# A change to a kernel

A Trainium2 kernel in raw Bass for eight cores. Each change is traced through the code before it is run; then its result is given, and at the end why.

## The inputs

From the reference program:

~~~python
kernel_name = 'mk_sandwich_d1_jaxref_1024_7984d3'
~~~

The reference program's inputs, by name, type and shape, before any split over the cores:

~~~text
L0_attn_hidden_state: float32 [32, 2048, 1024]
L0_attn_Wq: float32 [1024, 1024]
L0_attn_bq: float32 [1024]
L0_attn_Wk: float32 [1024, 1024]
L0_attn_bk: float32 [1024]
L0_attn_Wv: float32 [1024, 1024]
L0_attn_bv: float32 [1024]
L0_attn_Wo: float32 [1024, 1024]
L0_attn_bo: float32 [1024]
L0_ffn_W_r: float32 [1024, 1024]
L0_ffn_W_k: float32 [1024, 1024]
L0_ffn_W_v: float32 [1024, 1024]
L0_ffn_mu_r: float32 [1024]
L0_ffn_mu_k: float32 [1024]
~~~

## The kernel

This version passes the check below. Parts that the changes do not touch are left out, as marked.

~~~python
import numpy as np
import ml_dtypes
import concourse.bass as bass
import concourse.mybir as mybir
from concourse.bass_utils import run_bass_kernel_spmd
from contextlib import ExitStack
F32 = mybir.dt.float32
BF16 = mybir.dt.bfloat16
FP16 = mybir.dt.float16
AF = mybir.ActivationFunctionType
ALU = mybir.AluOpType
D = 1024
S = 2048
BS = 512
NB = S // BS
NSEQ = 4
NIT = NSEQ * NB
EPS = 1e-5
PITCH = 528
PAIRS = [0, 4, 1, 5, 2, 6, 3, 7]
WNAMES = ["wv", "wq", "wk", "wo", "wr", "wk2", "wv2"]
NCH = 5
CH = 2048
def slots_of(it):
    return [0, 1, 2, 4] if it % NB == 0 else [0, 1, 2, 3, 4]
def has(b):
    return 0 <= b < NIT
def build_core():
    nc = bass.Bass("TRN2", target_bir_lowering=False, dynamic_dma_scratch_size=1024)
    st = ExitStack()
    xin = nc.dram_tensor("x", [NSEQ * S, D], F32, kind="ExternalInput").ap()
    out = nc.dram_tensor("out", [NSEQ * S, D], F32, kind="ExternalOutput").ap()
    wdram = {n: nc.dram_tensor(n, [128, 8 * D], F32, kind="ExternalInput").ap() for n in WNAMES}
    cst_d = nc.dram_tensor("cst", [128, 40], F32, kind="ExternalInput").ap()
    bo_d = nc.dram_tensor("bo", [1, D], F32, kind="ExternalInput").ap()
    cos_d = nc.dram_tensor("cosd", [4, 128, S], F32, kind="ExternalInput").ap()
    sin_d = nc.dram_tensor("sind", [4, 128, S], F32, kind="ExternalInput").ap()
    tri_d = nc.dram_tensor("trid", [128, 256], BF16, kind="ExternalInput").ap()
    wbf = {n: nc.dram_tensor(n + "_bf", [128, 8 * D], BF16).ap() for n in ("wv", "wq", "wk", "wr", "wk2")}
    sb = lambda name, shape, dtype: st.enter_context(nc.sbuf_tensor(name, shape, dtype))
    ring = sb("ring", [128, NCH * CH], BF16)
    res = sb("res", [128, 8 * CH], BF16)
    qT = sb("qT", [128, 8 * BS], BF16)
    kT = [sb("kT%d" % i, [128, 8 * BS], BF16) for i in range(2)]
    vx = [sb("vx%d" % i, [128, 4 * 1040], BF16) for i in range(2)]
    P = [sb("P%d" % i, [128, 5120], BF16) for i in range(2)]
    aT = sb("aT", [128, 8 * BS], BF16)
    h2T = sb("h2T", [128, 8 * PITCH], BF16)
# ... lines 49 to 61 left out
    sinb = [sb("sinb%d" % i, [128, BS], F32)[:, :] for i in range(2)] + [P[1][:, 8 * BS:10 * BS].bitcast(F32)]
    um = [oa[i // 2][:, BS * (i % 2):BS * (i % 2 + 1)] for i in range(4)]
    bob = sb("bob", [128, D], F32)
    tri = sb("tri", [128, 256], BF16)
    cst = sb("csts", [128, 40], F32)
    bqs, bks, bvs, murs, muks = [cst[:, 8 * i:8 * i + 8] for i in range(5)]
    bvb = sb("bvb", [128, 8], BF16)
    small = sb("small", [128, 16 + 2 + 8 + 16 * 16], F32)
    omr, omk, neg4, mhalf = small[:, 0:8], small[:, 8:16], small[:, 16:17], small[:, 17:18]
    rc = [small[:, 18 + 4 * i:22 + 4 * i] for i in range(2)]
    lns = {}
    for k in range(4):
        for i in range(4):
            o = 26 + 16 * (4 * k + i)
            lns["xwyf"[k], i] = (small[:, o:o + 12], small[:, o + 12:o + 14], small[:, o + 14:o + 15],
                                 small[:, o + 15:o + 16])
    ps = lambda name, cols: st.enter_context(nc.psum_tensor(name, [128, cols], F32))
    sS = [ps("sA", 2 * BS), ps("sB", 2 * BS)]
    av = [ps("av0", BS), ps("av1", BS)]
    pj = [ps("pj0", BS), ps("pj1", BS)]
    sem = lambda name: st.enter_context(nc.semaphore(name))
    m_v, m_qk, m_sc, m_av = sem("m_v"), sem("m_qk"), sem("m_sc"), sem("m_av")
    m_r, m_k, m_f, m_wo, m_bf = sem("m_r"), sem("m_k"), sem("m_f"), sem("m_wo"), sem("m_bf")
    v_init, v_cst, v_bob = sem("v_init"), sem("v_cst"), sem("v_bob")
    v_rope, v_mask, v_rc, v_ao = sem("v_rope"), sem("v_mask"), sem("v_rc"), sem("v_ao")
    v_ka, v_fe, v_out, v_we = sem("v_ka"), sem("v_fe"), sem("v_out"), sem("v_we")
    v_hx, v_mix = sem("v_hx"), sem("v_mix")
    v_st = {k: sem("v_st_" + k) for k in "xwyf"}
    v_mv = {k: sem("v_mv_" + k) for k in "xwyf"}
    a_cast, a_v, a_exp, a_tanh, a_rel = sem("a_cast"), sem("a_v"), sem("a_exp"), sem("a_tanh"), sem("a_rel")
    a_on, a_hy, a_fn = sem("a_on"), sem("a_hy"), sem("a_fn")
    g_ve = {k: sem("g_ve_" + k) for k in "xwyf"}
    g_rs = {k: sem("g_rs_" + k) for k in "xwyf"}
    g_nm = {k: sem("g_nm_" + k) for k in "wyf"}
    g_rope, g_y, g_u, g_col, g_cast = sem("g_rope"), sem("g_y"), sem("g_u"), sem("g_col"), sem("g_cast")
    two = lambda name: [sem("%s%d" % (name, i)) for i in range(2)]
    d_cst, d_tri, d_bob = sem("d_cst"), sem("d_tri"), sem("d_bob")
    d_ring = [sem("d_ring%d" % i) for i in range(NCH)]
    d_stg = [sem("d_stg%d" % i) for i in range(6)]
    d_lat = [sem("d_lat%d" % i) for i in range(3)]
    d_wst, d_wlt = sem("d_wst"), two("d_wlt")
    d_x, d_x0, d_hf, d_hx, d_ax = two("d_x"), two("d_x0"), two("d_hf"), two("d_hx"), two("d_ax")
    d_cs = [sem("d_cs%d" % i) for i in range(3)]
    d_yo = two("d_yo")
    def view(t, off, dims):
        full = t[:, :]
        return bass.AP(full.tensor, off, [[full.shape[1], 128]] + dims)
    SC0 = [8 * sum(len(slots_of(i)) for i in range(it)) for it in range(NIT + 1)]
    def n_qk(it, p, wi, half):
        return 16 * it + 4 * p + 2 * wi + half + 1
    def n_rope(it, p, wi, half, q2):
        return 32 * it + 8 * p + 4 * wi + 2 * half + q2 + 1
    def n_ropeg(it, p, wi, q2):
        return 16 * it + 4 * p + 2 * wi + q2 + 1
    def n_sc(it, r, k):
        return SC0[it] + len(slots_of(it)) * r + k + 1
    def n_av(it, r, hd):
        return 16 * it + 2 * r + hd + 1
    def n_wo(it, j):
        return 8 * it + j + 1
    def n_mix(b, m):
        return 16 * b + m + 1
    def n_t(b, j):
        return 4 * b + j + 1
    def n_8(b, c):
        return 8 * b + c + 1
    def n_x(b, j, residual):
        if residual:
            before = 1 + 4 * b + (2 if b + 1 < NIT else 0)
        else:
            before = 0 if b == 0 else 1 + 4 * (b - 1)
        return 16 * (before + j // 2 + 1)
    def n_two(b, j):
        return 16 * (2 * b + j // 2 + 1)
    CS = [0, 1, 2, 0]
    def n_cs(b, p):
        return 32 * (2 * b + (2 if p == 3 else 1)) if CS[p] == 0 else 32 * (b + 1)
    NAMES = ["r%d" % i for i in range(8)] + ["v3"] + ["%s%d" % (w, p) for p in range(4) for w in "qk"]
    POINT = {n: i for i, n in enumerate(NAMES)}
    def at(it, name):
        return len(NAMES) * it + POINT[name]
    FIRST = [("wv", c) for c in range(4)] + [(n, c) for c in range(4) for n in ("wq", "wk")]
    LATE = [(n, c) for n in ("wo", "wk2", "wr", "wv2") for c in range(4)]
    uses, given, load_at = [], [], []
    def use(name, b, c, point):
        if has(b) and not (b == 0 and name in ("wq", "wk")):
            i = len(uses)
            first = at(0, "r0")
            if i > 0:
                first = max(first, load_at[i - 1])
            if i >= NCH:
                first = max(first, given[i - NCH])
            if b == 0 and (name, c) in LATE:
                first = max(first, at(0, "r%d" % (LATE.index((name, c)) // 2)))
            uses.append((name, b, c))
            given.append(point)
            load_at.append(first)
    for it in range(-1, NIT + 1):
# ... lines 160 to 162 left out
            use("wk2", it - 1, c, at(it, "r1" if c < 2 else "r2"))
        for c in range(4):
            use("wr", it - 1, c, at(it, "r3" if c < 2 else "r7"))
        for c in (0, 1):
            use("wv", it + 1, c, at(it, "v3"))
        for p in range(4):
            use("wq", it + 1, p, at(it, "q%d" % p))
            use("wk", it + 1, p, at(it, "k%d" % p))
    place = {u: i for i, u in enumerate(uses)}
    def chunk(name, b, c):
        if name in ("wo", "wv2"):
            return res, CH * (c + (4 if name == "wv2" else 0))
        if b == 0 and name in ("wq", "wk"):
            return res, CH * (2 * c + (1 if name == "wk" else 0))
        return ring, CH * (place[name, b, c] % NCH)
    def given_by(i):
        n, b, c = uses[i]
        if n == "wv":
            return m_v, n_8(b, 3 if c < 2 else 7)
        if n in ("wq", "wk"):
            return m_qk, n_qk(b, c, 0 if n == "wq" else 1, 1)
        if n == "wr":
            return m_r, n_8(b, 3 if c < 2 else 7)
        return m_k, n_8(b, 2 * c + 1)
    def stage(t):
        return t[:, 0:2 * CH].bitcast(F32)
    STAGE = [yb[:, 0:2 * D], yb[:, 2 * D:4 * D], stage(kact), stage(xr), stage(xk), stage(aT)]
    LSTAGE = [stage(xr), stage(xk), stage(tr)]
    def first_place(i):
        return ring[:, CH * i:CH * (i + 1)] if i < 4 else res[:, CH * (i - 4):CH * (i - 3)]
    def late_place(j):
        if j < 4:
            return res[:, CH * j:CH * (j + 1)]
        if j >= 12:
            return res[:, CH * (j - 8):CH * (j - 7)]
        return kact[:, CH * (j % 2):CH * (j % 2 + 1)]
    def load_weights(e, point):
        for i in range(4, len(uses)):
            if load_at[i] != point:
                continue
            n, b, c = uses[i]
            if b == 0 and (n, c) in LATE:
                j = LATE.index((n, c))
                e.wait_ge(d_wlt[j % 2], 16 * (j // 2 - 1))
            elif b == 1:
                e.wait_ge(d_wst, 16 * 12)
            dm = e.dma_start(out=ring[:, CH * (i % NCH):CH * (i % NCH + 1)], in_=wbf[n][:, CH * c:CH * (c + 1)])
            if i >= NCH:
                s, v = given_by(i - NCH)
                dm._wait_ge(s, v)
            dm.then_inc(d_ring[i % NCH], 16)
    def program_sync(e):
        def load_first(i):
            n, c = FIRST[i]
            dm = e.dma_start(out=STAGE[i % 6], in_=wdram[n][:, CH * c:CH * (c + 1)])
            if i >= 6:
                dm._wait_ge(a_cast, i - 5)
            dm.then_inc(d_stg[i % 6], 16)
        def store_first(i):
            n, c = FIRST[i]
            e.dma_start(out=wbf[n][:, CH * c:CH * (c + 1)], in_=first_place(i))._wait_ge(a_cast, i + 1).then_inc(d_wst, 16)
        def load_late(j):
            n, c = LATE[j]
            dm = e.dma_start(out=LSTAGE[j % 3], in_=wdram[n][:, CH * c:CH * (c + 1)])
            if j < 3:
                dm._wait_ge(a_cast, 12)
            else:
                dm._wait_ge(g_cast, j - 2)
            dm.then_inc(d_lat[j % 3], 16)
        def store_late(j):
            n, c = LATE[j]
            if 4 <= j < 12:
                e.dma_start(out=wbf[n][:, CH * c:CH * (c + 1)], in_=late_place(j))._wait_ge(
                    g_cast, j + 1).then_inc(d_wlt[j % 2], 16)
        def load_x(b, j, residual):
            sl = j % 2
            src = xin[BS * b + 128 * j:BS * b + 128 * (j + 1), :]
            if b == 0 and j >= 2 and not residual:
                e.dma_start(out=oa[sl][:, :], in_=src).then_inc(d_x0[sl], 16)
                return
            dm = e.dma_start(out=xs[sl][:, :], in_=src)
            if residual:
                if j >= 2:
                    dm._wait_ge(g_y, n_t(b, j - 2))
                elif has(b + 1):
                    dm._wait_ge(v_hx, n_t(b + 1, j + 2))
                else:
                    dm._wait_ge(g_y, n_t(b - 1, j + 2))
            elif j >= 2:
                dm._wait_ge(v_hx, n_t(b, j - 2))
            elif b == 1:
                dm._wait_ge(v_hx, n_t(0, j))
            elif b > 1:
                dm._wait_ge(g_y, n_t(b - 2, j + 2))
            dm.then_inc(d_x[sl], 16)
        def load_cs(b, p):
            if not has(b):
                return
            sl, n = CS[p], b % NB
            if p == 3:
                e.wait_ge(v_rope, n_rope(b, 0, 1, 1, 1))
            elif b > 0:
                if p == 2:
                    e.wait_ge(m_av, n_av(b - 1, 7, 1))
                else:
                    e.wait_ge(v_rope, n_rope(b - 1, 3 if p == 0 else 1, 1, 1, 1))
            e.dma_start(out=cosb[sl], in_=cos_d[p, :, n * BS:(n + 1) * BS]).then_inc(d_cs[sl], 16)
            e.dma_start(out=sinb[sl], in_=sin_d[p, :, n * BS:(n + 1) * BS]).then_inc(d_cs[sl], 16)
        def put_hfm(b, j):
            sl = j % 2
            if b > 0:
                e.wait_ge(m_v, n_8(b - 1, 7))
            e.dma_start_transpose(view(hfm, 128 * j, [[BS, 8], [1, 128]]), ht[sl][:, :])._wait_ge(
                v_hx, n_t(b, j)).then_inc(d_hf[sl], 16)
        def put_ao(it, r):
            if it > 0:
                e.wait_ge(m_wo, n_wo(it - 1, 7))
            e.dma_start_transpose(view(aT, BS * PAIRS[r], [[128, 4], [1, 128]]), ao[r % 2][:, :])._wait_ge(
                v_ao, n_av(it, r, 1)).then_inc(d_ax[r % 2], 16)
        def put_out(b, tj):
            e.dma_start(out=out[BS * b + 128 * tj:BS * b + 128 * (tj + 1), :], in_=y[tj])._wait_ge(
                v_out, n_t(b, tj)).then_inc(d_yo[tj % 2], 16)
        def put_h2(it, tj):
            sl = tj % 2
            if it > 0:
                e.wait_ge(g_col, it)
            e.dma_start_transpose(view(h2T, 16 + 128 * tj, [[PITCH, 8], [1, 128]]), ht[sl][:, :])._wait_ge(
                a_hy, n_t(it, tj)).then_inc(d_hx[sl], 16)
        e.dma_start(out=cst[:, :], in_=cst_d[:, :]).then_inc(d_cst, 16)
        for j in range(4):
# ... lines 293 to 313 left out
        load_x(1, 1, False)
        e.dma_start(out=bob[:, :], in_=bass.AP(bo_d.tensor, 0, [[0, 128], [1, D]])).then_inc(d_bob, 16)
        for j in range(3):
            load_late(j)
        for i in range(12):
            store_first(i)
        for it in range(NIT + 1):
            att, nxt, fin = has(it), has(it + 1), has(it - 1)
            for r in range(8):
                if r == 0 and it > 0 and nxt:
                    load_x(it + 1, 0, False)
                    load_x(it + 1, 1, False)
                if fin and r >= 6:
                    put_out(it - 1, r - 6)
                if nxt and 2 <= r <= 5:
                    put_hfm(it + 1, r - 2)
                    if r < 4:
                        load_x(it + 1, r, False)
                if att and r in (4, 5):
                    load_x(it, r - 4, True)
# ... lines 334 to 340 left out
                if att and r > 0:
                    put_ao(it, r - 1)
                load_weights(e, at(it, "r%d" % r))
            if att:
                put_ao(it, 7)
            load_cs(it + 1, 2)
            if fin:
                put_out(it - 1, 2)
                put_out(it - 1, 3)
            if att:
                load_x(it, 2, True)
                load_x(it, 3, True)
                put_h2(it, 0)
            load_cs(it + 1, 3)
            if att:
                for tj in range(1, 4):
                    put_h2(it, tj)
        for sl in range(2):
            e.wait_ge(d_yo[sl], n_two(NIT - 1, 3))
    def program_tensor(e):
        def need(name, b, c):
            if b == 0 and (name, c) in FIRST:
                e.wait_ge(a_cast, FIRST.index((name, c)) + 1)
            elif name == "wo":
                if b == 0:
                    e.wait_ge(g_cast, c + 1)
            elif name == "wv2":
                if b == 0:
                    e.wait_ge(g_cast, 12 + c + 1)
            else:
                i = place[name, b, c]
                e.wait_ge(d_ring[i % NCH], 16 * (i // NCH if i % NCH < 4 else i // NCH + 1))
        def v_first(it, g):
            if g == 0:
                need("wv", it, 0)
                need("wv", it, 1)
            e.wait_ge(d_hf[g % 2], n_two(it, g))
            if it > 0 and g % 2 == 0:
                e.wait_ge(a_exp, SC0[it])
# ... lines 380 to 416 left out
        def qk_step(it, p, wi):
            if has(it):
                qk_group(it, p, wi, 0)
                qk_group(it, p, wi, 1)
        def scores(it, r, k):
# ... lines 422 to 424 left out
            if k == 0:
                e.wait_ge(g_rope, n_ropeg(it, md % 4, 1, md // 4))
            if i < 2:
                e.wait_ge(v_rope, n_rope(it, 3, i, 1, 1))
# ... lines 429 to 461 left out
        def k_group(b, dk, part):
            if part == 0:
                if dk % 2 == 0:
                    need("wk2", b, dk // 2)
                if dk == 0:
                    e.wait_ge(v_mix, n_mix(b, 7))
                if dk >= 2:
                    e.wait_ge(a_rel, n_8(b, dk - 2))
# ... lines 470 to 480 left out
        def r_group(b, g, part):
            hh, tj = g // 4, g % 4
            if part == 0:
# ... lines 484 to 486 left out
                if g == 0:
                    e.wait_ge(v_mix, n_mix(b, 15))
                if g < 2:
                    e.wait_ge(a_rel, n_8(b, 6 + g))
# ... lines 491 to 542 left out
        def fold_group(hh):
            need("wo", 0, 2 * hh)
            need("wo", 0, 2 * hh + 1)
            e.wait_ge(v_cst, 3)
            e.wait_ge(a_v, n_8(0, 6 + hh))
            for md in range(8):
                t, w = chunk("wo", 0, 2 * hh + md // 4)
                w = w + BS * (md % 4)
                m = e.matmul(pj[hh][:, :], view(bvb, md, [[0, 128]]), t[:, w:w + BS], start=md == 0, stop=md == 7)
            m.then_inc(m_bf, 1)
# ... lines 553 to 557 left out
        for it in range(NIT + 1):
# ... lines 559 to 616 left out
    def program_vector(e):
        e.memset(mhalf, -0.5).then_inc(v_init, 1)
        e.memset(neg4, -4.0).then_inc(v_init, 1)
        e.memset(view(h2T, 15, [[PITCH, 8], [1, 1]]), 0.0).then_inc(v_init, 1)
        for b in range(2):
            e.memset(view(vx[b], 64, [[65, 64], [1, 1]]), 1.0).then_inc(v_init, 1)
        e.wait_ge(d_cst, 16)
        e.tensor_scalar(omr, murs, -1.0, 1.0, ALU.mult, ALU.add).then_inc(v_cst, 1)
        e.tensor_scalar(omk, muks, -1.0, 1.0, ALU.mult, ALU.add).then_inc(v_cst, 1)
        e.tensor_copy(bvb[:, :], bvs).then_inc(v_cst, 1)
        def stats(k, b, j, src):
            stt, mv, rs, nm = lns[k, j]
            e.bn_stats(stt[:, 0:6], src[:, 0:BS])
            e.bn_stats(stt[:, 6:12], src[:, BS:D]).then_inc(v_st[k], 1)
            e.bn_aggr(mv[:, :], stt[:, :])._wait_ge(v_st[k], n_t(b, j)).then_inc(v_mv[k], 1)
        def stats_x(b, j):
            if b == 0 and j >= 2:
                e.wait_ge(d_x0[j % 2], 16)
                stats("x", b, j, oa[j % 2])
            else:
                e.wait_ge(d_x[j % 2], n_x(b, j, False))
                stats("x", b, j, xs[j % 2])
        def stats_w(it, tj):
            e.wait_ge(v_we, n_wo(it, 4 + tj))
            stats("w", it, tj, y[tj])
        def stats_y(it, tj):
            e.wait_ge(g_y, n_t(it, tj))
            stats("y", it, tj, y[tj])
        def stats_f(b, tj):
            e.wait_ge(v_fe, n_8(b, 2 * tj + 1))
            stats("f", b, tj, oa[tj % 2])
        def norm_x(b, j):
            stt, mv, rs, nm = lns["x", j]
            src = oa[j % 2] if b == 0 and j >= 2 else xs[j % 2]
            if j >= 2:
                e.wait_ge(d_hf[j % 2], n_two(b, j - 2))
            elif b > 1:
                e.wait_ge(d_hx[j % 2], n_two(b - 2, j + 2))
            elif b == 1:
                e.wait_ge(d_hf[j % 2], n_two(0, j + 2))
            e.tensor_scalar(ht[j % 2][:, :], src[:, :], mv[:, 0:1], rs[:, :], ALU.subtract, ALU.mult)._wait_ge(
                g_rs["x"], n_t(b, j)).then_inc(v_hx, 1)
        def final(b, tj):
            e.tensor_tensor(y[tj], oa[tj % 2][:, :], y[tj], ALU.add)._wait_ge(a_fn, n_t(b, tj)).then_inc(v_out, 1)
        def rope(it, p, wi):
            if not has(it):
                return
            for half in range(2):
# ... lines 665 to 671 left out
                for q2 in range(2):
                    o = 2 * q2 + half
                    i = e.scalar_tensor_tensor(rsc[wi][:, BS * o:BS * (o + 1)], src, bias, tabs[q2], ALU.add, ALU.mult)
                    if half == 0 and (it > 0 or p > 0):
                        i._wait_ge(g_rope, n_ropeg(it, p, wi, q2) - 4)
                    i.then_inc(v_rope, 1)
        def mask(it, r, k):
# ... lines 679 to 690 left out
            else:
# ... lines 692 to 697 left out
                done = n_sc(it, r, ns - 1)
            e.tensor_tensor(a, a, m, ALU.mult)._wait_ge(a_exp, done).then_inc(v_mask, 1)
        def rc_wide(hd):
            return view(small, 18 + 4 * hd, [[1, 4], [0, 64]])
        def norm_av(it, r, hd):
            e.reciprocal(rc[hd].rearrange("p (a b) -> p a b", b=1), view(av[hd], 64, [[65, 4], [1, 1]]))._wait_ge(
                m_av, n_av(it, r, hd)).then_inc(v_rc, 1)
            if hd == 0 and (it > 0 or r >= 2):
                e.wait_ge(d_ax[r % 2], 16 * (4 * it + r // 2))
            e.tensor_tensor(view(ao[r % 2], 64 * hd, [[128, 4], [1, 64]]), view(av[hd], 0, [[65, 4], [1, 64]]),
                            rc_wide(hd), ALU.mult)._wait_ge(v_rc, n_av(it, r, hd)).then_inc(v_ao, 1)
        def square(b, dk):
            k = kact[:, BS * dk:BS * (dk + 1)]
            e.tensor_tensor(k, k, k, ALU.mult)._wait_ge(a_rel, n_8(b, dk)).then_inc(v_ka, 1)
        def gate(b, g):
            tj, hh, sl = g // 2, g % 2, (g // 2) % 2
            if hh == 0 and tj >= 2:
                e.wait_ge(v_out, n_t(b, tj - 2))
            e.wait_ge(a_tanh, n_8(b, 4 * hh + tj))
            e.scalar_tensor_tensor(oa[sl][:, BS * hh:BS * (hh + 1)], tr[:, D * tj + BS * hh:D * tj + BS * (hh + 1)], 1.0,
                                   pj[(tj + 1 + hh) % 2][:, :], ALU.add, ALU.mult)._wait_ge(
                m_f, n_8(b, g)).then_inc(v_fe, 1)
        def wo_bias(it, j):
            hh, tj = j // 4, j % 4
            if hh == 0:
                if it > 0:
                    e.wait_ge(d_yo[tj % 2], n_two(it - 1, tj))
                else:
                    e.wait_ge(a_cast, 12)
            if it == 0 and tj == 0:
                e.wait_ge(v_bob, hh + 1)
            e.tensor_tensor(y[tj][:, BS * hh:BS * (hh + 1)], pj[j % 2][:, :], bob[:, BS * hh:BS * (hh + 1)],
                            ALU.add)._wait_ge(m_wo, n_wo(it, j)).then_inc(v_we, 1)
        def mix(b, m):
            c, dst, mu = m % 8, (xk, xr)[m // 8], (muks, murs)[m // 8]
            if c == 0:
                if b > 0:
                    if m == 0:
                        e.wait_ge(m_k, n_8(b - 1, 7))
                    else:
                        e.wait_ge(m_r, n_8(b - 1, 7))
                else:
                    e.wait_ge(g_cast, 16)
            e.scalar_tensor_tensor(dst[:, BS * c:BS * (c + 1)], h2T[:, PITCH * c + 16:PITCH * c + 528], mu[:, c:c + 1],
                                   um[m % 4], ALU.mult, ALU.add)._wait_ge(g_u, n_mix(b, m)).then_inc(v_mix, 1)
        def fold(hh):
            if hh == 0:
                e.wait_ge(d_bob, 16)
            e.tensor_tensor(bob[:, BS * hh:BS * (hh + 1)], pj[hh][:, :], bob[:, BS * hh:BS * (hh + 1)], ALU.add)._wait_ge(
                m_bf, hh + 1).then_inc(v_bob, 1)
        for j in (0, 2):
# ... lines 749 to 755 left out
        for it in range(NIT + 1):
            att, nxt, fin = has(it), has(it + 1), has(it - 1)
            b = it - 1
            for r in range(8):
# ... lines 760 to 763 left out
                if fin:
# ... lines 765 to 769 left out
                    elif r == 2:
                        square(b, 3)
                        square(b, 4)
                        mix(b, 12)
                        square(b, 5)
                    elif r == 3:
                        square(b, 7)
                    else:
                        gate(b, 2 * r - 8)
                if nxt and 2 <= r <= 5:
                    norm_x(it + 1, r - 2)
                if att:
                    if r > 0:
                        norm_av(it, r - 1, 1)
                    mask(it, r, 1)
                if fin:
# ... lines 786 to 797 left out
                        mix(b, 14)
                        square(b, 6)
                        mix(b, 15)
                    elif r >= 4:
                        gate(b, 2 * r - 7)
                        stats_f(b, r - 4)
                        if r > 4:
                            final(b, r - 5)
                if nxt and 1 <= r <= 4:
                    stats_x(it + 1, r - 1)
            if att:
                norm_av(it, 7, 0)
                norm_av(it, 7, 1)
            if fin:
                final(b, 3)
            if it == 0:
                fold(0)
                fold(1)
            rope(it + 1, 0, 0)
            if att:
                for j in range(8):
# ... lines 819 to 834 left out
    def program_scalar(e):
        def cast(i):
            e.copy(first_place(i), STAGE[i % 6])._wait_ge(d_stg[i % 6], 16 * (i // 6 + 1)).then_inc(a_cast, 1)
        def v_copy(it, g):
            hh, tj = g // 4, g % 4
            if it == 0 and g == 0:
                e.wait_ge(v_init, 5)
            if it > 1 and g == 0:
                e.wait_ge(m_av, n_av(it - 1, 7, 1))
            src = sS[g // 2][:, BS * (g % 2):BS * (g % 2 + 1)] if hh == 0 else pj[g % 2][:, :]
            e.copy(view(vx[it % 2], 1040 * tj + 520 * hh, [[65, 8], [1, 64]]),
                   src.rearrange("p (a b) -> p a b", a=8))._wait_ge(m_v, n_8(it, g)).then_inc(a_v, 1)
        def exp(it, r, k):
            n, buf = it % NB, P[r % 2]
            sl = slots_of(it)
            s, i = sl[k], len(sl) * r + k
            qlo = 128 * (s + 1) if n == 0 and s < 3 else 0
            if k == 0 and r >= 2:
                e.wait_ge(m_av, n_av(it, r - 2, 1))
            elif k == 0:
                e.wait_ge(g_rope, n_ropeg(it, 3, r, 1))
            e.activation(out=view(buf, BS * s + qlo, [[2560, 2], [1, BS - qlo]]),
                         in_=view(sS[i % 2], qlo, [[BS, 2], [1, BS - qlo]]), func=AF.Exp, scale=0.125,
                         bias=neg4)._wait_ge(m_sc, n_sc(it, r, k)).then_inc(a_exp, 1)
        def tanh(b, g):
            hh, tj = g // 4, g % 4
            if g == 0:
                if b > 0:
                    e.wait_ge(v_fe, n_8(b - 1, 7))
                else:
                    e.wait_ge(g_cast, 16)
            bank = pj[g % 2] if g < 4 else pj[tj % 2]
            e.activation(out=tr[:, D * tj + BS * hh:D * tj + BS * (hh + 1)], in_=bank[:, :], func=AF.Tanh,
                         scale=0.5)._wait_ge(m_r, n_8(b, g)).then_inc(a_tanh, 1)
        def relu(b, dk):
            if dk == 0:
                if b > 0:
                    e.wait_ge(m_f, n_8(b - 1, 7))
                else:
                    e.wait_ge(d_wlt[0], 16 * 4)
                    e.wait_ge(d_wlt[1], 16 * 4)
            e.activation(out=kact[:, BS * dk:BS * (dk + 1)], in_=pj[dk % 2][:, :], func=AF.Relu)._wait_ge(
                m_k, n_8(b, dk)).then_inc(a_rel, 1)
        def norm_w(it, tj):
            stt, mv, rs, nm = lns["w", tj]
            e.activation(out=y[tj], in_=y[tj], func=AF.Identity, scale=rs[:, :], bias=nm[:, :])._wait_ge(
                g_nm["w"], n_t(it, tj)).then_inc(a_on, 1)
        def norm_y(it, tj):
            stt, mv, rs, nm = lns["y", tj]
            if tj >= 2:
                e.wait_ge(d_hx[tj % 2], n_two(it, tj - 2))
            elif has(it + 1):
                e.wait_ge(d_hf[tj % 2], n_two(it + 1, tj + 2))
            else:
                e.wait_ge(d_hx[tj % 2], n_two(it - 1, tj + 2))
            e.activation(out=ht[tj % 2][:, :], in_=y[tj], func=AF.Identity, scale=rs[:, :], bias=nm[:, :])._wait_ge(
                g_nm["y"], n_t(it, tj)).then_inc(a_hy, 1)
        def norm_f(b, tj):
            stt, mv, rs, nm = lns["f", tj]
            e.activation(out=oa[tj % 2][:, :], in_=oa[tj % 2][:, :], func=AF.Identity, scale=rs[:, :],
                         bias=nm[:, :])._wait_ge(g_nm["f"], n_t(b, tj)).then_inc(a_fn, 1)
        for i in range(4):
            cast(i)
        cast(4)
        for g in range(4):
            v_copy(0, g)
            cast(5 + g)
        for i in range(9, 12):
            cast(i)
        for it in range(NIT + 1):
            att, nxt, fin = has(it), has(it + 1), has(it - 1)
            b = it - 1
            def evict(r, i):
                if r == 0:
                    if att:
                        v_copy(it, 4 + i)
                elif fin:
                    if r < 3:
                        relu(b, 4 * r - 4 + i)
                    elif r == 3:
                        tanh(b, i)
                    elif i == 0:
                        tanh(b, r)
            for r in range(8):
                ns = len(slots_of(it))
                if att:
                    exp(it, r, 0)
                    exp(it, r, 1)
                evict(r, 0)
                if att:
                    exp(it, r, 2)
                if fin and r > 4:
                    norm_f(b, r - 5)
                if att and ns == 5:
                    exp(it, r, 3)
                evict(r, 1)
                if att:
                    exp(it, r, ns - 1)
                evict(r, 2)
                evict(r, 3)
            for g in range(4):
                if nxt:
                    v_copy(it + 1, g)
                if g == 1 and fin:
                    norm_f(b, 3)
            load_weights(e, at(it, "v3"))
            if att:
                norm_w(it, 0)
                norm_w(it, 1)
            load_weights(e, at(it, "q0"))
            if att:
                norm_w(it, 2)
                norm_w(it, 3)
                norm_y(it, 0)
            load_weights(e, at(it, "k0"))
            if att:
                norm_y(it, 1)
            load_weights(e, at(it, "q1"))
            if att:
                norm_y(it, 2)
            load_weights(e, at(it, "k1"))
            if att:
                norm_y(it, 3)
            for p in (2, 3):
                load_weights(e, at(it, "q%d" % p))
                load_weights(e, at(it, "k%d" % p))
    def program_gpsimd(e):
        e.wait_ge(v_init, 3)
        def cast_late(j):
            if j == 0:
                e.wait_ge(a_cast, 12)
                e.wait_ge(m_qk, n_qk(0, 3, 1, 1))
                e.wait_ge(d_wst, 16 * 12)
            if 6 <= j < 12:
                e.wait_ge(d_wlt[j % 2], 16 * (j // 2 - 2))
            e.tensor_copy(late_place(j), LSTAGE[j % 3])._wait_ge(d_lat[j % 3], 16 * (j // 3 + 1)).then_inc(g_cast, 1)
        def rstd(k, b, j, eps):
            stt, mv, rs, nm = lns[k, j]
            e.tensor_scalar(mv[:, 1:2], mv[:, 1:2], eps, None, ALU.add)._wait_ge(v_mv[k], n_t(b, j)).then_inc(g_ve[k], 1)
            e.tensor_tensor(rs[:, :], mv[:, 1:2], mhalf, ALU.pow)._wait_ge(g_ve[k], n_t(b, j)).then_inc(g_rs[k], 1)
            if k != "x":
                e.tensor_scalar(nm[:, :], mv[:, 0:1], rs[:, :], -1.0, ALU.mult, ALU.mult)._wait_ge(
                    g_rs[k], n_t(b, j)).then_inc(g_nm[k], 1)
        def rope_sum(it, p, wi):
            if not has(it):
                return
            dst = qT if wi == 0 else kT[it % 2]
            if it > 0 and p == 0 and wi == 0:
                e.wait_ge(m_sc, SC0[it])
            for q2 in range(2):
                md = p + 4 * q2
                e.tensor_tensor(dst[:, BS * md:BS * (md + 1)], rsc[wi][:, BS * 2 * q2:BS * (2 * q2 + 1)],
                                rsc[wi][:, BS * (2 * q2 + 1):BS * (2 * q2 + 2)],
                                ALU.subtract if q2 == 0 else ALU.add)._wait_ge(
                    v_rope, n_rope(it, p, wi, 1, q2)).then_inc(g_rope, 1)
        def add_x(it, tj):
            e.wait_ge(d_x[tj % 2], n_x(it, tj, True))
            e.tensor_tensor(y[tj], y[tj], xs[tj % 2][:, :], ALU.add)._wait_ge(a_on, n_t(it, tj)).then_inc(g_y, 1)
        def older(b, m):
            c, om = m % 8, (omk, omr)[m // 8]
            if m == 0:
                e.wait_ge(d_hx[0], n_two(b, 2))
                e.wait_ge(d_hx[1], n_two(b, 3))
                e.wait_ge(v_cst, 3)
                if b > 0:
                    e.wait_ge(v_out, n_t(b - 1, 3))
            i = e.tensor_scalar(um[m % 4], h2T[:, PITCH * c + 15:PITCH * c + 527], om[:, c:c + 1], None, ALU.mult)
            if m >= 4:
                i._wait_ge(v_mix, n_mix(b, m) - 4)
            i.then_inc(g_u, 1)
        def carry(b):
            e.wait_ge(v_mix, n_mix(b, 15))
            new = view(h2T, 15, [[PITCH, 8], [1, 1]])
            if b % NB == NB - 1:
                e.memset(new, 0.0).then_inc(g_col, 1)
            else:
                e.tensor_copy(new, view(h2T, 527, [[PITCH, 8], [1, 1]])).then_inc(g_col, 1)
        for j in range(4):
            rstd("x", 0, j, EPS)
        for p in range(4):
            rope_sum(0, p, 0)
            rope_sum(0, p, 1)
        for it in range(NIT + 1):
            att, nxt, fin = has(it), has(it + 1), has(it - 1)
            b = it - 1
            for r in range(8):
                if fin and r == 0:
                    for m in range(4, 8):
                        older(b, m)
                if fin and r == 1:
                    for m in range(8, 12):
                        older(b, m)
                if nxt and 2 <= r <= 5:
                    rstd("x", it + 1, r - 2, EPS)
                if fin and r == 2:
                    for m in range(12, 16):
                        older(b, m)
                    carry(b)
                if it == 0:
                    cast_late(2 * r)
                    cast_late(2 * r + 1)
                if fin and r > 4:
                    rstd("f", b, r - 5, 4 * EPS)
            if fin:
                rstd("f", b, 3, 4 * EPS)
            rope_sum(it + 1, 0, 0)
            if att:
                rstd("w", it, 0, EPS)
                rstd("w", it, 1, EPS)
                add_x(it, 0)
                rstd("w", it, 2, EPS)
                add_x(it, 1)
                rstd("w", it, 3, EPS)
                add_x(it, 2)
            rope_sum(it + 1, 0, 1)
            if att:
                rstd("y", it, 0, EPS)
                add_x(it, 3)
                rstd("y", it, 1, EPS)
            rope_sum(it + 1, 1, 0)
            if att:
                rstd("y", it, 2, EPS)
            rope_sum(it + 1, 1, 1)
            if att:
                rstd("y", it, 3, EPS)
            rope_sum(it + 1, 2, 0)
            rope_sum(it + 1, 2, 1)
            rope_sum(it + 1, 3, 0)
            if att:
                for m in range(4):
                    older(it, m)
            rope_sum(it + 1, 3, 1)
    with nc.allow_low_precision(reason="bf16 matmul operands"):
        with nc.Block() as block:
            @block.sync
            def _(eng):
                program_sync(eng)
            @block.tensor
            def _(eng):
                program_tensor(eng)
            @block.vector
            def _(eng):
                program_vector(eng)
            @block.scalar
            def _(eng):
                program_scalar(eng)
            @block.gpsimd
            def _(eng):
                program_gpsimd(eng)
    st.close()
    return nc
def make_consts():
    half = D // 2
    j = np.arange(half, dtype=np.float64)
    inv = 1.0 / (10000.0 ** (j / half))
    t = np.arange(S, dtype=np.float64)
    ang = t[None, :] * inv[:, None]
    cos = np.cos(ang).astype(np.float32).reshape(4, 128, S)
    sin = np.sin(ang).astype(np.float32).reshape(4, 128, S)
    ii = np.arange(128)
    tri0 = np.where(ii[:, None] >= ii[None, :], 1.0, 0.0)
    tri4 = np.where(ii[:, None] <= ii[None, :], 1.0, 0.0)
    return cos, sin, np.concatenate([tri0, tri4], axis=1).astype(ml_dtypes.bfloat16)
# ... lines 1098 to 1113 left out
def kernel(L0_attn_hidden_state, L0_attn_Wq, L0_attn_bq, L0_attn_Wk, L0_attn_bk,
           L0_attn_Wv, L0_attn_bv, L0_attn_Wo, L0_attn_bo,
           L0_ffn_W_r, L0_ffn_W_k, L0_ffn_W_v, L0_ffn_mu_r, L0_ffn_mu_k):
    x = np.asarray(L0_attn_hidden_state)
    weights = (L0_attn_Wq, L0_attn_bq, L0_attn_Wk, L0_attn_bk, L0_attn_Wv, L0_attn_bv,
               L0_attn_Wo, L0_attn_bo, L0_ffn_W_r, L0_ffn_W_k, L0_ffn_W_v,
               L0_ffn_mu_r, L0_ffn_mu_k)
    nc = build_core()
    in_maps = [make_inmap(x[4 * i:4 * (i + 1)], weights) for i in range(8)]
    res = run_bass_kernel_spmd(nc, in_maps, core_ids=list(range(8)))
    outs = [np.asarray(r["out"]).reshape(NSEQ, S, D) for r in res.results]
    return np.concatenate(outs, axis=0)
~~~

## The check

Each version is built for the chip and then run in the instruction-level simulator with its race detector on. The run must end, and the outputs must be finite and agree with the reference within bounds. A version can fail by a data race, a semaphore race, a deadlock, NaN or inf, wrong values, a read of memory that it has not written, or a refusal by the build. The simulator fills memory that was never written with NaN and refuses most reads of bytes that still belong to an earlier tile.

## Change 1, to the kernel above

~~~diff
--- before.py
+++ after.py
@@ -37,6 +37,9 @@
     sin_d = nc.dram_tensor("sind", [4, 128, S], F32, kind="ExternalInput").ap()
     tri_d = nc.dram_tensor("trid", [128, 256], BF16, kind="ExternalInput").ap()
     wbf = {n: nc.dram_tensor(n + "_bf", [128, 8 * D], BF16).ap() for n in ("wv", "wq", "wk", "wr", "wk2")}
+    def view(t, off, dims):
+        full = t[:, :]
+        return bass.AP(full.tensor, off, [[full.shape[1], 128]] + dims)
     sb = lambda name, shape, dtype: st.enter_context(nc.sbuf_tensor(name, shape, dtype))
     ring = sb("ring", [128, NCH * CH], BF16)
     res = sb("res", [128, 8 * CH], BF16)
@@ -66,15 +69,18 @@
     cst = sb("csts", [128, 40], F32)
     bqs, bks, bvs, murs, muks = [cst[:, 8 * i:8 * i + 8] for i in range(5)]
     bvb = sb("bvb", [128, 8], BF16)
-    small = sb("small", [128, 16 + 2 + 8 + 16 * 16], F32)
+    small = sb("small", [128, 16 + 2 + 8 + 16 * 16 + 1], F32)
     omr, omk, neg4, mhalf = small[:, 0:8], small[:, 8:16], small[:, 16:17], small[:, 17:18]
+    mhalf2 = view(small, 17, [[0, 2]])
     rc = [small[:, 18 + 4 * i:22 + 4 * i] for i in range(2)]
-    lns = {}
+    lns, lnp = {}, {}
     for k in range(4):
+        o = 26 + 64 * k
         for i in range(4):
-            o = 26 + 16 * (4 * k + i)
-            lns["xwyf"[k], i] = (small[:, o:o + 12], small[:, o + 12:o + 14], small[:, o + 14:o + 15],
-                                 small[:, o + 15:o + 16])
+            lns["xwyf"[k], i] = (small[:, o + 12 * i:o + 12 * i + 12], small[:, o + 48 + 2 * i:o + 50 + 2 * i],
+                                 small[:, o + 56 + i:o + 57 + i], small[:, o + 60 + i:o + 61 + i])
+        for i in range(2):
+            lnp["xwyf"[k], i] = (view(small, o + 49 + 4 * i, [[2, 2]]), small[:, o + 56 + 2 * i:o + 58 + 2 * i])
     ps = lambda name, cols: st.enter_context(nc.psum_tensor(name, [128, cols], F32))
     sS = [ps("sA", 2 * BS), ps("sB", 2 * BS)]
     av = [ps("av0", BS), ps("av1", BS)]
@@ -89,11 +95,11 @@
     v_st = {k: sem("v_st_" + k) for k in "xwyf"}
     v_mv = {k: sem("v_mv_" + k) for k in "xwyf"}
     a_cast, a_v, a_exp, a_tanh, a_rel = sem("a_cast"), sem("a_v"), sem("a_exp"), sem("a_tanh"), sem("a_rel")
-    a_on, a_hy, a_fn = sem("a_on"), sem("a_hy"), sem("a_fn")
+    a_on, a_hy, a_fn, a_u = sem("a_on"), sem("a_hy"), sem("a_fn"), sem("a_u")
     g_ve = {k: sem("g_ve_" + k) for k in "xwyf"}
     g_rs = {k: sem("g_rs_" + k) for k in "xwyf"}
     g_nm = {k: sem("g_nm_" + k) for k in "wyf"}
-    g_rope, g_y, g_u, g_col, g_cast = sem("g_rope"), sem("g_y"), sem("g_u"), sem("g_col"), sem("g_cast")
+    g_rope, g_y, g_col, g_cast = sem("g_rope"), sem("g_y"), sem("g_col"), sem("g_cast")
     two = lambda name: [sem("%s%d" % (name, i)) for i in range(2)]
     d_cst, d_tri, d_bob = sem("d_cst"), sem("d_tri"), sem("d_bob")
     d_ring = [sem("d_ring%d" % i) for i in range(NCH)]
@@ -102,10 +108,7 @@
     d_wst, d_wlt = sem("d_wst"), two("d_wlt")
     d_x, d_x0, d_hf, d_hx, d_ax = two("d_x"), two("d_x0"), two("d_hf"), two("d_hx"), two("d_ax")
     d_cs = [sem("d_cs%d" % i) for i in range(3)]
-    d_yo = two("d_yo")
-    def view(t, off, dims):
-        full = t[:, :]
-        return bass.AP(full.tensor, off, [[full.shape[1], 128]] + dims)
+    d_yo = [sem("d_yo%d" % i) for i in range(4)]
     SC0 = [8 * sum(len(slots_of(i)) for i in range(it)) for it in range(NIT + 1)]
     def n_qk(it, p, wi, half):
         return 16 * it + 4 * p + 2 * wi + half + 1
@@ -119,6 +122,8 @@
         return 16 * it + 2 * r + hd + 1
     def n_wo(it, j):
         return 8 * it + j + 1
+    def n_p(b, j):
+        return 2 * b + j // 2 + 1
     def n_mix(b, m):
         return 16 * b + m + 1
     def n_t(b, j):
@@ -166,8 +171,8 @@
         for c in (0, 1):
             use("wv", it + 1, c, at(it, "v3"))
         for p in range(4):
-            use("wq", it + 1, p, at(it, "q%d" % p))
-            use("wk", it + 1, p, at(it, "k%d" % p))
+            use("wq", it + 1, p, at(it, "q%d" % p) if p < 3 else at(it + 1, "r0"))
+            use("wk", it + 1, p, at(it, "k%d" % p) if p < 3 else at(it + 1, "r0"))
     place = {u: i for i, u in enumerate(uses)}
     def chunk(name, b, c):
         if name in ("wo", "wv2"):
@@ -281,7 +286,7 @@
                 v_ao, n_av(it, r, 1)).then_inc(d_ax[r % 2], 16)
         def put_out(b, tj):
             e.dma_start(out=out[BS * b + 128 * tj:BS * b + 128 * (tj + 1), :], in_=y[tj])._wait_ge(
-                v_out, n_t(b, tj)).then_inc(d_yo[tj % 2], 16)
+                v_out, n_t(b, tj)).then_inc(d_yo[tj], 16)
         def put_h2(it, tj):
             sl = tj % 2
             if it > 0:
@@ -323,8 +328,8 @@
                 if r == 0 and it > 0 and nxt:
                     load_x(it + 1, 0, False)
                     load_x(it + 1, 1, False)
-                if fin and r >= 6:
-                    put_out(it - 1, r - 6)
+                if fin and r == 7:
+                    put_out(it - 1, 0)
                 if nxt and 2 <= r <= 5:
                     put_hfm(it + 1, r - 2)
                     if r < 4:
@@ -345,18 +350,17 @@
                 put_ao(it, 7)
             load_cs(it + 1, 2)
             if fin:
-                put_out(it - 1, 2)
-                put_out(it - 1, 3)
+                for tj in range(1, 4):
+                    put_out(it - 1, tj)
             if att:
                 load_x(it, 2, True)
                 load_x(it, 3, True)
-                put_h2(it, 0)
             load_cs(it + 1, 3)
             if att:
-                for tj in range(1, 4):
+                for tj in range(4):
                     put_h2(it, tj)
-        for sl in range(2):
-            e.wait_ge(d_yo[sl], n_two(NIT - 1, 3))
+        for tj in range(4):
+            e.wait_ge(d_yo[tj], 16 * NIT)
     def program_tensor(e):
         def need(name, b, c):
             if b == 0 and (name, c) in FIRST:
@@ -721,7 +725,7 @@
             hh, tj = j // 4, j % 4
             if hh == 0:
                 if it > 0:
-                    e.wait_ge(d_yo[tj % 2], n_two(it - 1, tj))
+                    e.wait_ge(d_yo[tj], 16 * it)
                 else:
                     e.wait_ge(a_cast, 12)
             if it == 0 and tj == 0:
@@ -739,7 +743,7 @@
                 else:
                     e.wait_ge(g_cast, 16)
             e.scalar_tensor_tensor(dst[:, BS * c:BS * (c + 1)], h2T[:, PITCH * c + 16:PITCH * c + 528], mu[:, c:c + 1],
-                                   um[m % 4], ALU.mult, ALU.add)._wait_ge(g_u, n_mix(b, m)).then_inc(v_mix, 1)
+                                   um[m % 4], ALU.mult, ALU.add)._wait_ge(a_u, n_mix(b, m)).then_inc(v_mix, 1)
         def fold(hh):
             if hh == 0:
                 e.wait_ge(d_bob, 16)
@@ -775,6 +779,8 @@
                     elif r == 3:
                         square(b, 7)
                     else:
+                        if r >= 6:
+                            final(b, r - 6)
                         gate(b, 2 * r - 8)
                 if nxt and 2 <= r <= 5:
                     norm_x(it + 1, r - 2)
@@ -801,14 +807,13 @@
                     elif r >= 4:
                         gate(b, 2 * r - 7)
                         stats_f(b, r - 4)
-                        if r > 4:
-                            final(b, r - 5)
                 if nxt and 1 <= r <= 4:
                     stats_x(it + 1, r - 1)
             if att:
                 norm_av(it, 7, 0)
                 norm_av(it, 7, 1)
             if fin:
+                final(b, 2)
                 final(b, 3)
             if it == 0:
                 fold(0)
@@ -878,7 +883,7 @@
         def norm_w(it, tj):
             stt, mv, rs, nm = lns["w", tj]
             e.activation(out=y[tj], in_=y[tj], func=AF.Identity, scale=rs[:, :], bias=nm[:, :])._wait_ge(
-                g_nm["w"], n_t(it, tj)).then_inc(a_on, 1)
+                g_nm["w"], n_p(it, tj)).then_inc(a_on, 1)
         def norm_y(it, tj):
             stt, mv, rs, nm = lns["y", tj]
             if tj >= 2:
@@ -888,11 +893,25 @@
             else:
                 e.wait_ge(d_hx[tj % 2], n_two(it - 1, tj + 2))
             e.activation(out=ht[tj % 2][:, :], in_=y[tj], func=AF.Identity, scale=rs[:, :], bias=nm[:, :])._wait_ge(
-                g_nm["y"], n_t(it, tj)).then_inc(a_hy, 1)
+                g_nm["y"], n_p(it, tj)).then_inc(a_hy, 1)
         def norm_f(b, tj):
             stt, mv, rs, nm = lns["f", tj]
             e.activation(out=oa[tj % 2][:, :], in_=oa[tj % 2][:, :], func=AF.Identity, scale=rs[:, :],
                          bias=nm[:, :])._wait_ge(g_nm["f"], n_t(b, tj)).then_inc(a_fn, 1)
+        def older(b, m):
+            c, om = m % 8, (omk, omr)[m // 8]
+            if m == 0:
+                e.wait_ge(d_hx[0], n_two(b, 2))
+                e.wait_ge(d_hx[1], n_two(b, 3))
+                e.wait_ge(v_cst, 3)
+                if b > 0:
+                    e.wait_ge(g_col, b)
+                    e.wait_ge(v_out, n_t(b - 1, 3))
+            i = e.activation(out=um[m % 4], in_=h2T[:, PITCH * c + 15:PITCH * c + 527], func=AF.Identity,
+                             scale=om[:, c:c + 1])
+            if m >= 4:
+                i._wait_ge(v_mix, n_mix(b, m) - 4)
+            i.then_inc(a_u, 1)
         for i in range(4):
             cast(i)
         cast(4)
@@ -923,15 +942,26 @@
                 evict(r, 0)
                 if att:
                     exp(it, r, 2)
-                if fin and r > 4:
-                    norm_f(b, r - 5)
+                if fin and r == 0:
+                    older(b, 4)
                 if att and ns == 5:
                     exp(it, r, 3)
                 evict(r, 1)
+                if fin and r < 3:
+                    older(b, (5, 8, 12)[r])
                 if att:
                     exp(it, r, ns - 1)
                 evict(r, 2)
+                if fin and r < 3:
+                    older(b, (6, 9, 13)[r])
                 evict(r, 3)
+                if fin and r == 0:
+                    older(b, 7)
+                elif fin and r < 3:
+                    older(b, (10, 14)[r - 1])
+                    older(b, (11, 15)[r - 1])
+                if fin and r > 4:
+                    norm_f(b, r - 5)
             for g in range(4):
                 if nxt:
                     v_copy(it + 1, g)
@@ -946,18 +976,18 @@
                 norm_w(it, 2)
                 norm_w(it, 3)
                 norm_y(it, 0)
+                norm_y(it, 1)
             load_weights(e, at(it, "k0"))
-            if att:
-                norm_y(it, 1)
             load_weights(e, at(it, "q1"))
             if att:
                 norm_y(it, 2)
+                norm_y(it, 3)
             load_weights(e, at(it, "k1"))
-            if att:
-                norm_y(it, 3)
-            for p in (2, 3):
-                load_weights(e, at(it, "q%d" % p))
-                load_weights(e, at(it, "k%d" % p))
+            load_weights(e, at(it, "q2"))
+            if att:
+                for m in range(4):
+                    older(it, m)
+            load_weights(e, at(it, "k2"))
     def program_gpsimd(e):
         e.wait_ge(v_init, 3)
         def cast_late(j):
@@ -975,6 +1005,15 @@
             if k != "x":
                 e.tensor_scalar(nm[:, :], mv[:, 0:1], rs[:, :], -1.0, ALU.mult, ALU.mult)._wait_ge(
                     g_rs[k], n_t(b, j)).then_inc(g_nm[k], 1)
+        def rstd_pair(k, b, i):
+            var, rs = lnp[k, i]
+            n = n_p(b, 2 * i)
+            e.tensor_scalar(var, var, EPS, None, ALU.add)._wait_ge(v_mv[k], n_t(b, 2 * i + 1)).then_inc(g_ve[k], 1)
+            e.tensor_tensor(rs, var, mhalf2, ALU.pow)._wait_ge(g_ve[k], n).then_inc(g_rs[k], 1)
+            for t in range(2):
+                stt, mv, r1, n1 = lns[k, 2 * i + t]
+                o = e.tensor_scalar(n1[:, :], mv[:, 0:1], r1[:, :], -1.0, ALU.mult, ALU.mult)._wait_ge(g_rs[k], n)
+            o.then_inc(g_nm[k], 1)
         def rope_sum(it, p, wi):
             if not has(it):
                 return
@@ -990,18 +1029,6 @@
         def add_x(it, tj):
             e.wait_ge(d_x[tj % 2], n_x(it, tj, True))
             e.tensor_tensor(y[tj], y[tj], xs[tj % 2][:, :], ALU.add)._wait_ge(a_on, n_t(it, tj)).then_inc(g_y, 1)
-        def older(b, m):
-            c, om = m % 8, (omk, omr)[m // 8]
-            if m == 0:
-                e.wait_ge(d_hx[0], n_two(b, 2))
-                e.wait_ge(d_hx[1], n_two(b, 3))
-                e.wait_ge(v_cst, 3)
-                if b > 0:
-                    e.wait_ge(v_out, n_t(b - 1, 3))
-            i = e.tensor_scalar(um[m % 4], h2T[:, PITCH * c + 15:PITCH * c + 527], om[:, c:c + 1], None, ALU.mult)
-            if m >= 4:
-                i._wait_ge(v_mix, n_mix(b, m) - 4)
-            i.then_inc(g_u, 1)
         def carry(b):
             e.wait_ge(v_mix, n_mix(b, 15))
             new = view(h2T, 15, [[PITCH, 8], [1, 1]])
@@ -1018,17 +1045,9 @@
             att, nxt, fin = has(it), has(it + 1), has(it - 1)
             b = it - 1
             for r in range(8):
-                if fin and r == 0:
-                    for m in range(4, 8):
-                        older(b, m)
-                if fin and r == 1:
-                    for m in range(8, 12):
-                        older(b, m)
                 if nxt and 2 <= r <= 5:
                     rstd("x", it + 1, r - 2, EPS)
-                if fin and r == 2:
-                    for m in range(12, 16):
-                        older(b, m)
+                if fin and r == 3:
                     carry(b)
                 if it == 0:
                     cast_late(2 * r)
@@ -1039,31 +1058,19 @@
                 rstd("f", b, 3, 4 * EPS)
             rope_sum(it + 1, 0, 0)
             if att:
-                rstd("w", it, 0, EPS)
-                rstd("w", it, 1, EPS)
+                rstd_pair("w", it, 0)
                 add_x(it, 0)
-                rstd("w", it, 2, EPS)
+                rstd_pair("w", it, 1)
                 add_x(it, 1)
-                rstd("w", it, 3, EPS)
                 add_x(it, 2)
+                rstd_pair("y", it, 0)
+                add_x(it, 3)
             rope_sum(it + 1, 0, 1)
             if att:
-                rstd("y", it, 0, EPS)
-                add_x(it, 3)
-                rstd("y", it, 1, EPS)
-            rope_sum(it + 1, 1, 0)
-            if att:
-                rstd("y", it, 2, EPS)
-            rope_sum(it + 1, 1, 1)
-            if att:
-                rstd("y", it, 3, EPS)
-            rope_sum(it + 1, 2, 0)
-            rope_sum(it + 1, 2, 1)
-            rope_sum(it + 1, 3, 0)
-            if att:
-                for m in range(4):
-                    older(it, m)
-            rope_sum(it + 1, 3, 1)
+                rstd_pair("y", it, 1)
+            for p in range(1, 4):
+                rope_sum(it + 1, p, 0)
+                rope_sum(it + 1, p, 1)
     with nc.allow_low_precision(reason="bf16 matmul operands"):
         with nc.Block() as block:
             @block.sync
~~~

### Trace

1. The hunks in order.
- `view` moves above the allocations.
- `small` grows by one column. The `lns` layout is regrouped per kind, with new `lnp` pairs and `mhalf2`.
- Semaphores: `a_u` replaces `g_u`, and `d_yo` goes from two to four.
- `n_p` is new. The `given` points of `wq`/`wk` with p=3 move to `at(it + 1, "r0")`.
- Sync: `put_out` and `put_h2(it, 0)` move, and the final waits become `16 * NIT`.
- Vector: the `wo_bias` wait changes, `mix` waits on `a_u`, and `final` moves later.
- Scalar: `norm_w`/`norm_y` wait by pair, `older` arrives, `norm_f` moves, and the load points are reordered.
- GpSimd: `rstd_pair` is added, `older` leaves, `carry` moves to r==3, and the tail is reordered.

2. Layout of `small`. For k=3, o = 26+192 = 218. Statistics fill 218..265, `mv` 266..273, rs 274..277 and nm 278..281. The width is now 283, so everything is inside. For pair i, `view(small, o + 49 + 4 * i, [[2, 2]])` gives o+49, o+51 for i=0 and o+53, o+55 for i=1. These are the second elements of `mv` (o+48+2t+1), which is the variance. rs `o+56+2i` matches tiles 2i and 2i+1. `mhalf2` repeats column 17 with step 0, and `memset(mhalf, -0.5)` precedes it through `e.wait_ge(v_init, 3)` on GpSimd. The growth is 4 bytes a partition. All operands are SBUF, so GpSimd may take them.

3. `rstd_pair` counts. In block `it` the `w` kind gives two increments each to `g_ve`, `g_rs` and `g_nm`. `n_p(it, 0)=2it+1` and `n_p(it, 2)=2it+2`. The first add waits on `v_mv` at n_t(b,1) or n_t(b,3), which vector still raises once per tile. Kinds x and f keep `rstd` and `n_t`, so no count is mixed.
Can `norm_w(it, 0)` read nm of tile 0 early, since only the last `o` increments? Each Q7 core serves its own 16 partitions and works through its instructions one after the other, and the Trainium skill states that an instruction completes only when all eight cores have finished. Completion of the second therefore covers the first. The per-partition operands stay on one core, so no core reads another core's partitions.

4. Ring points. Order of uses per iteration: wv0 wv1 q0 k0 q1 k1 q2 k2 q3 k3, then lines 160 to 162 (left out; `given_by` implies wv chunks 2 and 3), then wk2 and wr. The list order is unchanged, so slots and `need` counts do not move. With five slots, q3 loads at k0's point, k3 at q1's, wv2 at k1's, wv3 at q2's and wk2 chunk 0 at k2's. Chunks 1 and 2 of wk2 follow q3 and k3 and now load at r0 on sync.
Does any load fall on points q3 or k3, which scalar no longer serves? `load_at` is a maximum of earlier points and `given`, and no `given` equals them now. The new r0 loads wait on `m_qk` of p=3 of that block, raised in the previous tail. For b=0, chunk 1 has j=5 and waits `d_wlt[1]` at 16, its first store.

5. Output slots. `d_yo[tj]` rises 16 per block. At block it, `wo_bias` waits `16 * it`, which covers blocks 0..it-1, and the end waits `16 * NIT`. One store per semaphore is in flight, since the next store depends on `wo_bias`.
`put_out(it-1, 0)` at sync r7 needs `final(b, 0)`, now at vector r6. The others follow `put_ao(it, 7)` and precede the residual loads, which `wo_bias` does not feed, so there is no loop here.

6. `final` against `gate`. `gate(b, 4)` at r=6 waits `v_out` n_t(b,0), and `final(b, 0)` stands before it. `gate(b, 6)` at r=7 waits n_t(b,1), after `final(b, 1)`. These need `norm_f` 0 and 1 at the ends of scalar r5 and r6, which need `stats_f` 0 and 1 at vector r4 and r5. Tile 2 uses `stats_f` at r6 and `norm_f` at r7, with `final` in the tail; tile 3 follows in the tail. All edges point forward.

7. `older` on scalar. It writes `um[m % 4]`. For m>=4 it waits mix m-4, and `mix` waits `a_u` n_mix(b,m), so each buffer alternates. For m<4 it waits `v_out` n_t(b-1,3), which follows all earlier readers and the gates sharing `oa`. `om` is ready by `v_cst` 3, the tile by both `d_hx`, and column 15 by `g_col` b.
Does removing program order with `carry` open a race on column 15? `carry` waits mix 15, which waits older 15, and scalar runs in queue order. The next `older(b, 0)` waits `g_col` >= b, raised by `carry(b-1)` as its b-th increment. `put_h2` waits `g_col` too.
ScalarE takes a pointer scale, and `tanh` already omits bias.

8. Can `older` between exps block scalar? At r0, older 4 and 5 precede the last exp and need mix 0 and 1. `mask(it, r, 1)` may wait on that last exp, so mix 0 and 1 must come before it on vector. Lines 760 to 769 are left out, but that branch sits ahead of the mask. No printed line puts the mixes later.
At r1, relu 0 needs mix 7 through `k_group`, so older 7 at r0's end precedes it. At r2 the printed order is square 3, square 4, mix 12, square 5. Scalar has relu 4, relu 5, then older 12 before the last exp. Mix 12 waits older 12, which needs mix 8, and square 5 needs relu 5, already issued. Older 13 to 15 need mixes 9 to 11; no printed line closes a cycle.

9. `carry` at r==3 sits after `rstd("x", it + 1, 1)`, which needs `stats_x(it + 1, 1)` at vector r2. Mix 15 is printed in the second half, before the r>=4 branch. The next rstd x, at r4, serves `norm_x` at r=4, so nothing earlier waits on it.

10. GpSimd tail. `add_x` 0 precedes pair w1, then `add_x` 1 and 2, pair y0 and `add_x` 3, then rope_sum (0,1), pair y1 and the rest. On vector, rope(p,wi) waits `g_rope` n-4: rope (1,1) needs sum (0,1), which is behind `stats_y` 1, and rope (2,0) needs sum (1,0), behind `stats_y` 3. Lines 819 to 834 are left out; the old GpSimd order placed y1 before sum (1,0) and y3 before sum (2,0), consistent with `stats_y` 3 preceding rope (2,0) on vector. That is compatibility, not proof.
On scalar, `norm_y` 0 and 1 precede the load for q3, and `norm_y` 2 and 3 that for wv2. Their pairs depend on ropes of p<=1, whose weights load at or before q0's point.

11. `put_h2(it, 0)` now follows `load_cs(it + 1, 3)`, which waits for rope (0,1). That rope's `g_rope` wait is at most 16·(it+1), met by the previous block. `norm_y` 2 waits `d_hx` of tile 0, but `load_x(it, 3)` and the cosine load precede it without needing `norm_y`. The chain is acyclic.

12. Forecast: no counted wait disagrees, and every moved read has an ordered writer. The riskiest new access is scalar's read of column 15 of `h2T` beside `carry`; `e.wait_ge(g_col, b)` and the chain mix 15 to `a_u` close it. What remains is a possible deadlock through the unprinted vector order in steps 8 and 10. A pass is expected.

Verdict before the run: it passes the check (chance of passing: 83 in 100).

### Result

The version passed the check. It also gave the right result on a Trainium2 chip.

## Why change 1 passed

A near version failed with a semaphore race:

~~~text
SemaphoreRace: DVE (I-17643) waits for semaphore $187 d_yo0 >= 16, which can be met by SP (I-213) (incremented it to 16) and also by SP (I-224) (incremented it to 32): on hardware the wait may pass after either.
~~~

From that version to this one:

~~~diff
--- before.py
+++ after.py
@@ -109,5 +109,5 @@
     d_x, d_x0, d_hf, d_hx, d_ax = two("d_x"), two("d_x0"), two("d_hf"), two("d_hx"), two("d_ax")
     d_cs = [sem("d_cs%d" % i) for i in range(3)]
-    d_yo = two("d_yo")
+    d_yo = [sem("d_yo%d" % i) for i in range(4)]
     SC0 = [8 * sum(len(slots_of(i)) for i in range(it)) for it in range(NIT + 1)]
     def n_qk(it, p, wi, half):
@@ -287,5 +287,5 @@
         def put_out(b, tj):
             e.dma_start(out=out[BS * b + 128 * tj:BS * b + 128 * (tj + 1), :], in_=y[tj])._wait_ge(
-                v_out, n_t(b, tj)).then_inc(d_yo[tj % 2], 16)
+                v_out, n_t(b, tj)).then_inc(d_yo[tj], 16)
         def put_h2(it, tj):
             sl = tj % 2
@@ -360,6 +360,6 @@
                 for tj in range(4):
                     put_h2(it, tj)
-        for sl in range(2):
-            e.wait_ge(d_yo[sl], n_two(NIT - 1, 3))
+        for tj in range(4):
+            e.wait_ge(d_yo[tj], 16 * NIT)
     def program_tensor(e):
         def need(name, b, c):
@@ -726,5 +726,5 @@
             if hh == 0:
                 if it > 0:
-                    e.wait_ge(d_yo[tj % 2], n_two(it - 1, tj))
+                    e.wait_ge(d_yo[tj], 16 * it)
                 else:
                     e.wait_ge(a_cast, 12)
~~~

The easiest place to break was the output-store semaphore. The change moves `put_out(it - 1, 0)` from r == 6 to r == 7 and `put_out(it - 1, 1)` from r == 7 into the sync tail with tiles 2 and 3. No wait on `d_yo` stands between the stores of tiles 0 and 2 (or of 1 and 3), and in this version each pair can be in flight together. The kernel before the change had no such wait either and passed; the text shown does not say why the detector accepted it.

In the near version both shared `d_yo[tj % 2]`. Its message says a DVE wait for `d_yo0 >= 16` can be met by SP I-213 or by I-224. These are `put_out(0, 0)` and `put_out(0, 2)`, the first two stores that raise `d_yo0`, and the wait is in `wo_bias(1, 0)`, the only vector wait on it with `n_two(it - 1, tj)` equal to 16. The Trainium skill's DMA page gives the ground: a DMA's increment of 16 comes from engines that finish independently, and completion is not FIFO per issuing engine, so two DMAs in flight on one semaphore can fill each other's count.

Here `d_yo[tj]` is raised by one store per block. `wo_bias` waits `16 * it` before it rewrites `y[tj]`, and the next `put_out(b, tj)` waits `v_out`, which follows that rewrite. Thus each semaphore has one store outstanding and each threshold one increment that meets it.

The other new risk, `older` on the scalar engine beside `carry`, is held by `e.wait_ge(g_col, b)` and by the chain from `a_u` to mix 15. The run passed in the simulator and on a chip.

The trace in hindsight. Step 5 decided it: "one store per semaphore is in flight". Step 12 ranked column 15 of `h2T` as riskiest, while the near version failed at `d_yo`.

Step 5 is false in saying that `wo_bias` does not feed the residual loads: `load_x(it, 2, True)` waits `g_y` n_t(it,0), which needs `add_x`, `norm_w`, `stats_w` and so `wo_bias`. There is no loop because the stores that `wo_bias` waits for are issued ahead of those loads.

Step 4's "no `given` equals them now" is not fully proved by the printed lines, since `given` also takes the unprinted uses of lines 160 to 162. The pass fits it: a load at point q3 or k3 would now never be issued.

Steps 8 and 10 leaned on left-out vector lines and marked them so. The pass settles their deadlock doubt for this version.

To carry over. When DMA stores are moved so that two using one semaphore can be in flight together, check that every increment a wait does not count is ordered after that wait or after the increments it counts; a semaphore per in-flight buffer, waited on before the buffer's next store, does this.
